# A change to a kernel

A Trainium2 kernel in Tile for eight cores. Each change is traced through the code before it is run; then its result is given, and at the end why.

## The reference

~~~python
import numpy as np
import jax
import jax.numpy as jnp
def _softmax(x, axis=-1):
    return jax.nn.softmax(x, axis=axis)
def _gelu(x):
    return jax.nn.gelu(x, approximate=True)
def _silu(x):
    return jax.nn.silu(x)
def _sigmoid(x):
    return jax.nn.sigmoid(x)
def _layernorm(x, axis=-1, eps=1e-05):
    m = jnp.mean(x, axis=axis, keepdims=True)
    v = jnp.var(x, axis=axis, keepdims=True)
    return (x - m) / jnp.sqrt(v + eps)
def _scatter_add(tgt, idx, src, axis=0):
    return tgt.at[idx].add(src)
def _segment_sum(src, seg, n):
    return jax.ops.segment_sum(src, seg, n)
kernel_name = 'mk_seq_postln_d1_jaxref_r8_803af0'
def setup_float32(seed: int=0):
    np.random.seed(seed)
    _w = jnp.asarray
    def _L0_attn_setup():
        import jax, jax.numpy as jnp
        import numpy as np
        NUM_HEADS = 16
        HIDDEN = 128
        HEAD_DIM = HIDDEN // NUM_HEADS
        def _rope_cos_sin(S, head_dim):
            inv = 1.0 / 10000.0 ** (jnp.arange(0, head_dim, 2, dtype=jnp.float32) / head_dim)
            t = jnp.arange(S, dtype=jnp.float32)
            ang = jnp.outer(t, inv)
            return (jnp.cos(ang), jnp.sin(ang))
        def _apply_rope(x, cos, sin):
            B, S, nh, hd = x.shape
            xr = x[..., 0::2]
            xi = x[..., 1::2]
            c = cos[None, :, None, :]
            s = sin[None, :, None, :]
            or_ = xr * c - xi * s
            oi_ = xr * s + xi * c
            return jnp.stack([or_, oi_], axis=-1).reshape(B, S, nh, hd)
        key = jax.random.key(0)
        k1, k2, k3, k4, k5 = jax.random.split(key, 5)
        std = 1.0 / np.sqrt(HIDDEN)
        return {'x': jax.random.normal(k1, (2, 256, HIDDEN), dtype=jnp.float32), 'wq': jax.random.normal(k2, (HIDDEN, HIDDEN), dtype=jnp.float32) * std, 'wk': jax.random.normal(k3, (HIDDEN, HIDDEN), dtype=jnp.float32) * std, 'wv': jax.random.normal(k4, (HIDDEN, HIDDEN), dtype=jnp.float32) * std, 'wo': jax.random.normal(k5, (HIDDEN, HIDDEN), dtype=jnp.float32) * std}
    _L0_attn_in = _L0_attn_setup()
    def _L0_ffn_setup():
        import jax, jax.numpy as jnp
        import numpy as np
        key = jax.random.key(0)
        kx, kw = jax.random.split(key)
        x = jax.random.normal(kx, (32, 512, 128), dtype=jnp.float32)
        weight = jax.random.normal(kw, (128, 128), dtype=jnp.float32) * 0.01
        return {'x': x, 'weight': weight}
    _L0_ffn_in = _L0_ffn_setup()
    _d = {'L0_attn_x': _L0_attn_in['x'], 'L0_attn_wq': _L0_attn_in['wq'], 'L0_attn_wk': _L0_attn_in['wk'], 'L0_attn_wv': _L0_attn_in['wv'], 'L0_attn_wo': _L0_attn_in['wo'], 'L0_ffn_weight': _L0_ffn_in['weight']}
    _x0 = _d['L0_attn_x']
    _d['L0_attn_x'] = jax.random.normal(jax.random.fold_in(jax.random.key(0), 1), (16, 512, 128), dtype=_x0.dtype)
    del _x0
    return _d
def reference_float32(L0_attn_x, L0_attn_wq, L0_attn_wk, L0_attn_wv, L0_attn_wo, L0_ffn_weight):
    def _L0_attn_ref(x, wq, wk, wv, wo):
        import jax, jax.numpy as jnp
        import numpy as np
        NUM_HEADS = 16
        HIDDEN = 128
        HEAD_DIM = HIDDEN // NUM_HEADS
        def _rope_cos_sin(S, head_dim):
            inv = 1.0 / 10000.0 ** (jnp.arange(0, head_dim, 2, dtype=jnp.float32) / head_dim)
            t = jnp.arange(S, dtype=jnp.float32)
            ang = jnp.outer(t, inv)
            return (jnp.cos(ang), jnp.sin(ang))
        def _apply_rope(x, cos, sin):
            B, S, nh, hd = x.shape
            xr = x[..., 0::2]
            xi = x[..., 1::2]
            c = cos[None, :, None, :]
            s = sin[None, :, None, :]
            or_ = xr * c - xi * s
            oi_ = xr * s + xi * c
            return jnp.stack([or_, oi_], axis=-1).reshape(B, S, nh, hd)
        B, S, H = x.shape
        nh, hd = (NUM_HEADS, HEAD_DIM)
        xq = jnp.einsum('bsh,oh->bso', x, wq).reshape(B, S, nh, hd)
        xk = jnp.einsum('bsh,oh->bso', x, wk).reshape(B, S, nh, hd)
        xv = jnp.einsum('bsh,oh->bso', x, wv).reshape(B, S, nh, hd)
        cos, sin = _rope_cos_sin(S, hd)
        xq = _apply_rope(xq.astype(jnp.float32), cos, sin).astype(x.dtype)
        xk = _apply_rope(xk.astype(jnp.float32), cos, sin).astype(x.dtype)
        scores = jnp.einsum('bqhd,bkhd->bhqk', xq, xk) / np.sqrt(hd)
        probs = jax.nn.softmax(scores.astype(jnp.float32), axis=-1).astype(xq.dtype)
        out = jnp.einsum('bhqk,bkhd->bqhd', probs, xv).reshape(B, S, nh * hd)
        return jnp.einsum('bso,ho->bsh', out, wo)
    def _L0_ffn_ref(x, weight):
        import jax, jax.numpy as jnp
        import numpy as np
        b_weight = jnp.sign(weight)
        return jnp.einsum('bsi,oi->bso', x, b_weight)
    x = L0_attn_x
    x = _layernorm(x + _L0_attn_ref(x, L0_attn_wq, L0_attn_wk, L0_attn_wv, L0_attn_wo), axis=-1)
    x = _layernorm(x + _L0_ffn_ref(x, L0_ffn_weight), axis=-1)
    return x
_drawn_inputs = setup_float32
def setup_float32(seed=0):
    import zlib
    import numpy as np
    out = dict(_drawn_inputs(seed))
    spreads = {}
    factors = {}
    for name, (base, spread) in spreads.items():
        noise = np.random.default_rng([zlib.crc32(name.encode()), seed]).standard_normal(out[name].shape)
        drawn = base * np.exp(spread * noise) if base else spread * noise
        out[name] = jnp.asarray(drawn.astype(out[name].dtype))
    for name, factor in factors.items():
        out[name] = (out[name] * factor).astype(out[name].dtype)
    return out
def setup_inputs():
    return {k: jnp.asarray(v).astype(jnp.bfloat16) for k, v in setup_float32(0).items()}
def reference(**inputs):
    out = reference_float32(**{k: v.astype(jnp.float32) for k, v in inputs.items()})
    return jax.tree.map(lambda v: v.astype(jnp.bfloat16), out)
~~~

## The kernel

This version passes the check below.

~~~python
from contextlib import ExitStack
import ml_dtypes
import numpy as np
import concourse.bass as bass
from concourse import mybir
F32 = mybir.dt.float32
BF16 = mybir.dt.bfloat16
I32 = mybir.dt.int32
ALU = mybir.AluOpType
ACTF = mybir.ActivationFunctionType
AX = mybir.AxisListType
ENG = mybir.EngineType
S = 512
H = 128
NH = 16
HD = 8
EPS = 1e-5
GRP = 3
EARLY = (2, 2, 2, 2)
SHORT = 38
WARM = (2,)
BLOCKS = [(0, 0, 256), (0, 256, 256), (1, 0, 256), (1, 256, 128), (1, 384, 96), (1, 480, 32)]
LAST = len(BLOCKS) - 1
NP = 16
LIMIT = 70.0
def input_shard_spec():
    return {"L0_attn_x": (("core_a", "core_b", "hbm"), None, None)}
def _consts():
    o = np.arange(128)
    inv = 1.0 / 10000.0 ** (np.arange(0, HD, 2, dtype=np.float32) / HD)
    ang = np.outer(inv[(o % HD) // 2], np.arange(S, dtype=np.float32))
    cos = np.cos(ang)
    sin = np.sin(ang) * np.where(o % 2 == 0, -1.0, 1.0)[:, None]
    kmask = np.zeros((128, 4), np.float32)
    hsum = np.zeros((128, NH), np.float32)
    for r in range(128):
        kmask[r, (r % 32) // 8] = 1.0
        hsum[r, r // 8] = 1.0
    bf = lambda v: np.ascontiguousarray(np.concatenate(v, axis=1).astype(ml_dtypes.bfloat16))
    return bf([cos[:, :256], sin[:, :256], kmask, hsum]), bf([cos[:, 256:], sin[:, 256:]])
def kernel(tc, ins, outs):
    nc = tc.nc
    x, wq, wk, wv, wo, wf = (ins[k] for k in ("L0_attn_x", "L0_attn_wq", "L0_attn_wk", "L0_attn_wv", "L0_attn_wo", "L0_ffn_weight"))
    out = outs[0]
    c0, c1 = _consts()
    c0_d = nc.inline_tensor(c0, "cst_0")
    c1_d = nc.inline_tensor(c1, "cst_1")
    scale = float(1.0 / np.sqrt(HD))
    with ExitStack() as es:
        cst = es.enter_context(tc.sbuf_pool(name="cst", bufs=1))
        work = es.enter_context(tc.sbuf_pool(name="work", bufs=2))
        pp = es.enter_context(tc.sbuf_pool(name="pp", bufs=NP))
        es.enter_context(tc.manual_schedule(engines={ENG.PE, ENG.Activation, ENG.DVE, ENG.SP, ENG.Pool}))
        c0_t = cst.tile([128, c0.shape[1]], BF16, name="c0_t")
        c1_t = cst.tile([128, c1.shape[1]], BF16, name="c1_t")
        w_t = {n: cst.tile([128, 128], BF16, name=f"w_{n}") for n in ("q", "k", "v", "o", "f")}
        x_t = cst.tile([128, 2, 4, H], BF16, name="x_t")
        x0 = x[0].rearrange("(p t) h -> p t h", t=4)
        nc.sync.dma_start(out=x_t[0:72, 0], in_=x0[0:72])
        nc.sync.dma_start(out=w_t["k"][:], in_=wk[:, :])
        nc.gpsimd.dma_start(out=w_t["q"][:], in_=wq[:, :])
        nc.sync.dma_start(out=c0_t[:], in_=c0_d[:, :])
        nc.sync.dma_start(out=x_t[72:128, 0], in_=x0[72:128])
        nc.sync.dma_start(out=c1_t[:], in_=c1_d[:, :])
        nc.sync.dma_start(out=x_t[:, 1], in_=x[1].rearrange("(p t) h -> p t h", t=4))
        nc.sync.dma_start(out=w_t["v"][:], in_=wv[:, :])
        nc.sync.dma_start(out=w_t["o"][:], in_=wo[:, :])
        nc.sync.dma_start(out=w_t["f"][:], in_=wf[:, :])
        tabs = [[c0_t[:, 0:256], c0_t[:, 256:512]], [c1_t[:, 0:256], c1_t[:, 256:512]]]
        kmask = c0_t[:, 512:516]
        hsum = c0_t[:, 516:532]
        ident_t = cst.tile([128, 128], BF16, name="ident_t")
        swap_t = cst.tile([128, 128], BF16, name="swap_t")
        ones_t = cst.tile([128, 128], BF16, name="ones_t")
        nhalf = cst.tile([128, 2], F32, name="nhalf")
        eps2 = cst.tile([128, 1], F32, name="eps2")
        slow = cst.tile([128, 256], mybir.dt.int16, name="slow")
        vpad = cst.tile([128, 2, 4, NH, 32], BF16, name="vpad")
        zero = cst.tile([128, 256], BF16, name="zero")
        ident, swap = ident_t[:], swap_t[:]
        one_t = cst.tile([128, 1], BF16, name="one_t")
        nc.vector.memset(one_t[:], 1.0)
        nc.vector.memset(ones_t[:], 1.0)
        nc.gpsimd.affine_select(out=ident_t[:], in_=ones_t[:], compare_op=ALU.is_equal, fill=0.0, base=0, pattern=[[-1, 128]], channel_multiplier=1)
        nc.scalar.preload_act_table_set("natural_log_exp_and_others")
        iv = ident_t[:].rearrange("p (i two) -> p i two", two=2)
        sv = swap_t[:].rearrange("p (i two) -> p i two", two=2)
        nc.vector.tensor_copy(out=sv[:, :, 0], in_=iv[:, :, 1])
        nc.vector.tensor_copy(out=sv[:, :, 1], in_=iv[:, :, 0])
        nc.gpsimd.memset(nhalf[:], -0.5)
        nc.gpsimd.memset(eps2[:], EPS * EPS)
        every = [cst.tile([min(128, qn), qn * 1024 // min(128, qn)], BF16, name=f"every{i}") for i, (_, _, qn) in enumerate(BLOCKS)]
        cc = es.enter_context(tc.collective(replica_groups=[list(range(8))], shared_outs=[e[:] for e in every], sems=len(BLOCKS)))
        vp = vpad[:].rearrange("p b k (g i) c -> p (b k) g i c", i=2)
        def ready_vpad(b):
            nc.gpsimd.memset(vpad[:, b], 0.0)
            nc.gpsimd.memset(vp[:, 4 * b:4 * b + 4, :, 0, 16:17], 1.0)
            nc.gpsimd.memset(vp[:, 4 * b:4 * b + 4, :, 1, 24:25], 1.0)
        ready_vpad(0)
        wT = cst.tile([128, 5, 128], BF16, name="wT")
        wT0 = cst.tile([128, 2, 128], BF16, name="wT0")
        nc.vector.memset(wT0[:], 0.0)
        xT = cst.tile([128, 2, S], BF16, name="xT")
        q_t = cst.tile([128, 2, S], BF16, name="q_t")
        k_t = cst.tile([128, 2, S], BF16, name="k_t")
        kz = cst.tile([128, 4, 2, S], BF16, name="kz")
        sq = cst.tile([128, 2, 2, S], BF16, name="sq")
        def mask(b, sl, a):
            nc.vector.tensor_scalar(kz[:, a, b, sl], k_t[:, b, sl], kmask[:, a:a + 1], None, ALU.mult)
        h0, h1, full = slice(0, 256), slice(256, 512), slice(0, 512)
        pools = ExitStack()
        pstb = pools.enter_context(tc.psum_pool(name="pstb", bufs=1, side="right"))
        with ExitStack() as first:
            pst = first.enter_context(tc.psum_pool(name="pst", bufs=1))
            wps = [pst.tile([128, 128], BF16, name=f"wps{i}") for i in range(2)]
            wpk = pst.tile([128, 128], BF16, name="wpk", tag="pj2")
            pj = {i: pstb.tile([128, 256], F32, name=f"pj{i}") for i in (3, 0, 1)}
            xh0 = [pstb.tile([128, 2, 64], BF16, name=f"xh{i}", tag=f"xh{i}") for i in range(2)]
            def busy(n, i=3):
                nc.tensor.matmul(pj[i][:, 0:n], lhsT=one_t[:].to_broadcast([128, 128]), rhs=one_t[:].to_broadcast([128, n]), start=True, stop=True, skip_group_check=True)
            for n in [256] * 8 + [192]:
                busy(n)
            def xT_dst(hf):
                return xT[:, 0, 256 * hf:256 * hf + 256].rearrange("h (p t) -> h t p", t=4)
            def proj(i, w):
                nc.tensor.matmul(pj[i][:], lhsT=w, rhs=xT[:, 0, h0], start=True, stop=True)
            for t in range(4):
                nc.tensor.transpose(xh0[t // 2][:, t % 2], x_t[0:64, 0, t], ident_t[0:64, 0:64])
            nc.tensor.transpose(wps[0][:], w_t["k"][:], swap)
            nc.tensor.transpose(wpk[:], w_t["k"][:], ident)
            nc.vector.tensor_copy(out=xT_dst(0)[:, 0:2], in_=xh0[0][:])
            nc.scalar.copy(out=xT_dst(0)[:, 2:4], in_=xh0[1][:])
            nc.tensor.transpose(wps[1][:], w_t["q"][:], swap)
            wpq = pstb.tile([128, 128], BF16, name="wpq", tag="xh0")
            nc.tensor.transpose(wpq[:], w_t["q"][:], ident)
            for m, src in ((1, wps[0]), (0, wpk)):
                nc.vector.tensor_copy(out=wT0[:, m].rearrange("h (j c) -> h j c", j=4)[:, :, 0:8], in_=src[:].rearrange("h (j c) -> h j c", j=4)[:, :, 0:8])
            busy(96)
            nc.vector.tensor_copy(out=wT[:, 3], in_=wps[1][:])
            nc.scalar.copy(out=wT[:, 2], in_=wpq[:])
            nc.scalar.copy(out=wT[:, 0], in_=wpk[:])
            proj(1, wT0[:, 1])
            proj(0, wT0[:, 0])
            proj(3, wT[:, 3])
            pj[2] = pst.tile([128, 256], F32, name="pj2", tag="pj2")
            proj(2, wT[:, 2])
            ev = work.tile([128, 3, 2, 256], BF16, name="ev")
            ta = work.tile([128, 3, 256], BF16, name="ta")
            tb = work.tile([128, 3, 256], BF16, name="tb")
            nc.scalar.copy(out=ev[:, 0, 0], in_=pj[0][:])
            nc.scalar.copy(out=ev[:, 1, 0], in_=pj[2][:])
            nc.scalar.copy(out=wT[:, 1], in_=wps[0][:])
            nc.vector.tensor_mul(tb[:, 0], pj[1][:], tabs[0][1])
            nc.vector.tensor_mul(tb[:, 1], pj[3][:], tabs[0][1])
            nc.vector.tensor_mul(ta[:, 0], ev[:, 0, 0], tabs[0][0])
            nc.vector.tensor_mul(ta[:, 1], ev[:, 1, 0], tabs[0][0])
            nc.vector.tensor_add(kz[:, 0, 0, h0], ta[:, 0], tb[:, 0])
            nc.vector.tensor_add(q_t[:, 0, h0], ta[:, 1], tb[:, 1])
            xh0 = [pstb.tile([128, 2, 64], BF16, name=f"xg{i}", tag=f"xh{i}") for i in range(2)]
            for t in range(4):
                nc.tensor.transpose(xh0[t // 2][:, t % 2], x_t[64:128, 0, t], ident_t[64:128, 64:128])
            nc.scalar.copy(out=xT_dst(1)[:, 0:2], in_=xh0[0][:])
            nc.scalar.copy(out=xT_dst(1)[:, 2:4], in_=xh0[1][:])
            proj(0, wT[:, 0])
            proj(1, wT[:, 1])
            nc.scalar.copy(out=ev[:, 2, 0], in_=pj[0][:])
            nc.scalar.copy(out=ev[:, 2, 1], in_=pj[1][:])
            nc.vector.tensor_mul(ta[:, 2], ev[:, 2, 0], tabs[0][0])
            nc.vector.tensor_mul(tb[:, 2], ev[:, 2, 1], tabs[0][1])
            nc.vector.tensor_add(k_t[:, 0, h0], ta[:, 2], tb[:, 2])
            mask(0, h0, 1)
        ready_vpad(1)
        nc.gpsimd.memset(zero[:], 0.0)
        nc.gpsimd.memset(slow[:], 0)
        ps0 = es.enter_context(tc.psum_pool(name="ps0", bufs=1))
        pools.close()
        ps1 = es.enter_context(tc.psum_pool(name="ps1", bufs=1))
        pacc = es.enter_context(tc.psum_pool(name="pacc", bufs=1))
        pm = es.enter_context(tc.psum_pool(name="pm", bufs=1))
        warm = list(WARM)
        def rope_half(dst, n, b, hf, bank):
            sl = (h0, h1)[hf]
            pa = bank([128, 2, 256], F32)
            for _ in range(warm.pop(0) if warm else 0):
                nc.tensor.matmul(pa[:].rearrange("p m c -> p (m c)"), lhsT=one_t[:].to_broadcast([128, 128]), rhs=one_t[:].to_broadcast([128, 512]), start=True, stop=True, skip_group_check=True)
            for m in range(2):
                nc.tensor.matmul(pa[:, m], lhsT=wT[:, n + m], rhs=xT[:, b, sl], start=True, stop=True, skip_group_check=True)
            t1 = work.tile([128, 2, 256], BF16, name="t1")
            for m in range(2):
                nc.vector.tensor_mul(t1[:, m], pa[:, m], tabs[hf][m])
            nc.vector.tensor_add(dst[:, b, sl], t1[:, 0], t1[:, 1])
        def square(eng, n, b):
            src = (q_t, k_t)[n]
            eng.tensor_tensor(out=sq[:, n, b], in0=src[:, b], in1=src[:, b], op=ALU.mult)
        def wv_t(bank):
            t = bank([128, 1024], BF16)
            nc.tensor.transpose(t[:, 0:128], w_t["v"][:], ident)
            nc.vector.tensor_copy(out=wT[:, 4], in_=t[:, 0:128])
        def x1_t(bank):
            t = bank([128, 1024], BF16)
            for i in range(4):
                nc.tensor.transpose(t[:, i * 128:(i + 1) * 128], x_t[:, 1, i], ident)
            nc.vector.tensor_copy(out=xT[:, 1].rearrange("h (p t) -> h t p", t=4), in_=t[:, 0:512].rearrange("h (t p) -> h t p", t=4))
        def vproj(b, bank):
            pv = bank([128, S], F32)
            for kt in range(4):
                nc.tensor.matmul(pv[:, kt * 128:(kt + 1) * 128], lhsT=xT[:, b, kt * 128:(kt + 1) * 128], rhs=wT[:, 4], start=True, stop=True, skip_group_check=True)
            for i in range(2):
                src = pv[:].rearrange("p (g i d) -> p g i d", i=2, d=8)[:, :, i]
                dst = vpad[:, b].rearrange("p k (g i) c -> p (k g) i c", i=2)[:, :, i, 8 * i:8 * i + 8]
                nc.vector.tensor_copy(out=dst, in_=src)
        r1 = cst.tile([128, 2, 128], BF16, name="r1")
        r2 = cst.tile([128, 2, 128], BF16, name="r2")
        mT = cst.tile([128, 128], BF16, name="mT")
        wop = cst.tile([128, 2, 4, 32], BF16, name="wop")
        mm = cst.tile([128, 128], BF16, name="mm")
        cen = cst.tile([128, 128], BF16, name="cen")
        def ffn_a():
            s1 = work.tile([128, 128], BF16, name="s1")
            s2 = work.tile([128, 128], BF16, name="s2")
            nc.gpsimd.tensor_single_scalar(s1[:], w_t["f"][:], 0.0, ALU.is_gt)
            nc.gpsimd.tensor_single_scalar(s2[:], w_t["f"][:], 0.0, ALU.is_lt)
            nc.gpsimd.tensor_tensor(out=s1[:], in0=s1[:], in1=s2[:], op=ALU.subtract)
            nc.gpsimd.memset(wop[:], 0.0)
            nc.gpsimd.tensor_copy(out=wop[:, :, :, 0:16], in_=w_t["o"][:].rearrange("h (j p c) -> h p j c", p=2, c=16))
            nc.gpsimd.tensor_tensor(out=mT[:], in0=s1[:], in1=ident, op=ALU.add)
        def ffn_b(bank):
            nc.gpsimd.tensor_scalar(cen[:], ident, -1.0 / 128.0, None, ALU.add)
            nc.gpsimd.tensor_scalar(r1[:, 1], ident, -1.0 / 128.0, float(np.sqrt(EPS)), ALU.add, ALU.mult)
            pt = bank([128, S], F32)
            nc.tensor.matmul(pt[:, 0:128], lhsT=mT[:], rhs=cen[:], start=True, stop=True)
            nc.vector.tensor_copy(out=mm[:], in_=pt[:, 0:128])
        def ffn_c(bank):
            pg = bank([128, S], F32)
            nc.tensor.matmul(pg[:, 0:128], lhsT=cen[:], rhs=mm[:], start=True, stop=True)
            nc.vector.tensor_copy(out=r1[:, 0], in_=pg[:, 0:128])
        def ffn_d(bank):
            ph = bank([128, S], F32)
            nc.tensor.matmul(ph[:, 0:256], lhsT=w_t["o"][:], rhs=r1[:].rearrange("p a c -> p (a c)"), start=True, stop=True)
            nc.vector.tensor_copy(out=r2[:].rearrange("p a c -> p (a c)"), in_=ph[:, 0:256])
        gst = {}
        def guard_a(bank):
            pn = bank([128, 2, 8, NH], F32)
            for n in range(2):
                for t in range(8):
                    nc.tensor.matmul(pn[:, n, t], lhsT=sq[:, n, t // 4, (t % 4) * 128:(t % 4 + 1) * 128], rhs=hsum, start=True, stop=True, skip_group_check=True)
            nm = work.tile([128, 2, NH], BF16, name="nm")
            nc.vector.tensor_reduce(out=nm[:], in_=pn[:].rearrange("p n t h -> p n h t"), axis=AX.X, op=ALU.max)
            gst["nm"] = nm
        def guard_b(bank):
            pt = bank([128, 2, 128], BF16)
            for n in range(2):
                nc.tensor.transpose(pt[0:NH, n], gst["nm"][:, n], ident)
            m2 = work.tile([128, 2], F32, name="m2")
            nc.vector.tensor_reduce(out=m2[0:NH], in_=pt[0:NH], axis=AX.X, op=ALU.max)
            m1 = work.tile([128, 1], F32, name="m1")
            big = work.tile([128, 1], BF16, name="big")
            nc.vector.tensor_tensor(out=m1[0:NH], in0=m2[0:NH, 0:1], in1=m2[0:NH, 1:2], op=ALU.mult)
            nc.vector.tensor_scalar(m1[0:NH], m1[0:NH], (LIMIT / scale) ** 2, None, ALU.is_le)
            nc.vector.tensor_scalar(big[0:NH], m1[0:NH], -1.0, 1.0, ALU.mult, ALU.add)
            gst["big"] = big
        flag = cst.tile([1, 1], I32, name="flag")
        def guard_c(bank):
            pf = bank([128, S], F32)
            nc.tensor.matmul(pf[0:1, 0:1], lhsT=gst["big"][0:NH], rhs=ones_t[0:NH, 0:1], start=True, stop=True)
            nc.vector.tensor_copy(out=flag[:], in_=pf[0:1, 0:1])
        def slow_softmax():
            onT_slow = cst.tile([128, 2, 2 * S], BF16, name="onT_slow")
            woT = cst.tile([128, 2, 128], BF16, name="sl_woT")
            qs = cst.tile([128, 128], BF16, name="sl_q")
            kr = cst.tile([128, S], BF16, name="sl_kr")
            km = cst.tile([128, 1], F32, name="sl_km")
            vs = cst.tile([128, 4, 4, 16], BF16, name="sl_v")
            pq = cst.tile([128, S], BF16, name="sl_p")
            pqT = cst.tile([128, 4, 128], BF16, name="sl_pT")
            mx = cst.tile([128, 1], F32, name="sl_m")
            sm = cst.tile([128, 1], F32, name="sl_s")
            o64 = cst.tile([128, 4, 16], BF16, name="sl_o64")
            on = cst.tile([128, 128], BF16, name="sl_on")
            nc.vector.memset(onT_slow[:], 0.0)
            osl = onT_slow[:].rearrange("p n s -> p (n s)")
            va = vpad[:].rearrange("p b k (j a) c -> p b k j a c", a=4)
            with tc.For_i(0, 4, 1) as a, tc.For_i(0, 8, 1) as bt:
                b = bt // 4
                nc.vector.tensor_copy(out=qs[:], in_=q_t[:].rearrange("p b s -> p (b s)")[:, bass.ds(bt * 128, 128)])
                nc.vector.tensor_copy(out=km[:], in_=kmask[:, bass.ds(a, 1)])
                nc.vector.tensor_copy(out=kr[:], in_=k_t[:].rearrange("p b s -> p (b s)")[:, bass.ds(b * 512, 512)])
                nc.vector.tensor_scalar(kr[:], kr[:], km[:], None, ALU.mult)
                nc.vector.tensor_copy(out=vs[:], in_=va[:, bass.ds(b, 1), :, :, bass.ds(a, 1), 0:16].rearrange("p n k j m c -> p (n k) (j m) c"))
                for j in range(4):
                    rows = slice(32 * j, 32 * j + 32)
                    sp = pm.tile([128, 512], F32, name="sl_sp", tag="M")
                    nc.tensor.matmul(sp[:], lhsT=qs[rows, :], rhs=kr[rows], start=True, stop=True)
                    nc.vector.tensor_reduce(out=mx[:], in_=sp[:], axis=AX.X, op=ALU.max)
                    nc.vector.tensor_scalar(mx[:], mx[:], -scale, None, ALU.mult)
                    nc.scalar.activation(pq[:], sp[:], ACTF.Exp, bias=mx[:], scale=scale, accum_out=sm[:])
                    pt = pm.tile([128, 4, 128], BF16, name="sl_pt", tag="M")
                    for kt in range(4):
                        nc.tensor.transpose(pt[:, kt], pq[:, kt * 128:(kt + 1) * 128], ident)
                    nc.vector.tensor_copy(out=pqT[:], in_=pt[:])
                    av = pm.tile([128, 16], F32, name="sl_av", tag="M")
                    for kt in range(4):
                        nc.tensor.matmul(av[:], lhsT=pqT[:, kt], rhs=vs[:, kt, j], start=kt == 0, stop=kt == 3)
                    nc.vector.reciprocal(sm[:], sm[:])
                    nc.vector.tensor_scalar(o64[:, j], av[:], sm[:], None, ALU.mult)
                nc.vector.memset(on[:], 0.0)
                nc.vector.tensor_copy(out=on[:].rearrange("p (j c) -> p j c", j=4)[:, :, 0:16], in_=o64[:])
                pt = pm.tile([128, 1024], BF16, name="sl_ot", tag="M")
                nc.tensor.transpose(pt[:, 0:128], on[:], ident)
                ot = osl[:, bass.ds((a // 2) * 1024 + bt * 128, 128)]
                nc.vector.tensor_tensor(out=ot, in0=ot, in1=pt[:, 0:128], op=ALU.add)
            for p in range(2):
                pt = pm.tile([128, 1024], BF16, name="sl_wo", tag="M")
                nc.tensor.transpose(pt[:, 0:128], wop[:, p].rearrange("h j c -> h (j c)"), ident)
                nc.vector.tensor_copy(out=woT[:, p], in_=pt[:, 0:128])
            with tc.For_i(0, 2, 1) as b:
                ph = pm.tile([128, 512], F32, name="sl_h", tag="M")
                for p in range(2):
                    nc.vector.tensor_copy(out=kr[:], in_=osl[:, bass.ds(p * 1024 + b * 512, 512)])
                    nc.tensor.matmul(ph[:], lhsT=woT[:, p], rhs=kr[:], start=p == 0, stop=p == 1)
                xb = xT[:].rearrange("p b s -> p (b s)")[:, bass.ds(b * 512, 512)]
                nc.vector.tensor_tensor(out=xb, in0=xb, in1=ph[:], op=ALU.add)
            nc.vector.memset(slow[:], -1)
            nc.vector.memset(q_t[:], 0.0)
            for b in range(2):
                for i in range(2):
                    nc.vector.memset(vpad[:, b].rearrange("p k (g i) c -> p (k g) i c", i=2)[:, :, i, 8 * i:8 * i + 8], 0.0)
        def guard():
            fv = nc.values_load(flag[0:1, 0:1], min_val=0, max_val=NH)
            with tc.If(fv > 0):
                slow_softmax()
        groups = []
        steps = {}
        def emit(grp, width):
            for c, pieces in enumerate(grp):
                col = 0
                for key, a, j, kt, qs, n in pieces:
                    steps.setdefault(key, []).append((len(groups), c, col, a, j, kt, qs - BLOCKS[key[0]][1], n))
                    col += n
            groups.append((grp, width))
        seq = []
        for blk, (b, q0, qn) in enumerate(BLOCKS[:-2]):
            nk = 512 // qn
            order = [(a, kp) for kp in range(4 // nk) for a in range(4)] if blk == 0 else [(a, kp) for a in range(4) for kp in range(4 // nk)]
            for a, kp in order:
                for j in range(4):
                    seq.append([((blk, a, kp), a, j, nk * kp + h, q0, qn) for h in range(nk)])
        A, B = LAST - 1, LAST
        (b, qa, na), (_, qb, nb) = BLOCKS[A], BLOCKS[B]
        FIRST = 12
        def bank_a(a, j):
            return [((A, a, 0), a, j, kt, qa, na) for kt in range(4)]
        def bank_b(j):
            return [((B, 0 if 4 * a + kt < FIRST else 1, 0), a, j, kt, qb, nb) for a in range(4) for kt in range(4)]
        for a in range(4):
            seq.insert(len(seq) - 16 + 4 * a + EARLY[a], bank_a(a, 3) + bank_b(3)[4 * a:4 * a + 4])
        while seq:
            n = 2 if len(groups) == SHORT else GRP
            emit(seq[:n], 512)
            seq = seq[n:]
        for a in range(4):
            emit([bank_a(a, j) for j in range(3)], 4 * na)
        emit([bank_b(j)[:FIRST] for j in range(3)], nb * FIRST)
        emit([bank_b(j)[FIRST:] for j in range(3)], nb * (16 - FIRST))
        G = len(groups)
        quads = sorted(steps)
        done_at = {key: max(t[0] for t in steps[key]) for key in quads}
        ptiles = {}
        acc = {}
        def scores(g):
            sp = (ps0, ps1)[g % 2].tile([128, GRP, 512], F32, name="sp", tag="S")
            p = pp.tile([128, GRP, 512], BF16, name="p", tag="P")
            ptiles[g] = p
            grp, width = groups[g]
            for h in range(16):
                for c, pieces in enumerate(grp):
                    if h >= len(pieces):
                        continue
                    key, a, j, kt, q0, n = pieces[h]
                    b = BLOCKS[key[0]][0]
                    col = sum(t[-1] for t in pieces[:h])
                    rows = slice(32 * j, 32 * j + 32)
                    nc.tensor.matmul(sp[:, c, col:col + n], lhsT=kz[rows, a, b, kt * 128:(kt + 1) * 128], rhs=q_t[rows, b, q0:q0 + n], start=True, stop=True, skip_group_check=True)
            n = len(grp)
            nc.scalar.activation(p[:, 0:n, 0:width], sp[:, 0:n, 0:width], ACTF.Exp, scale=scale)
        def av(key):
            blk = key[0]
            b, q0, qn = BLOCKS[blk]
            if blk not in acc:
                acc[blk] = pacc.tile([128, 2 * qn], F32, name="acc", tag="A")[:]
            for g, c, col, a, j, kt, q, n in sorted(steps[key], key=lambda t: (t[3], t[5], t[4])):
                dst = acc[blk].rearrange("p (a q) -> p a q", a=2)[32 * j:32 * j + 32, a // 2]
                pt = ptiles[g][:, c, col:col + n]
                vt = vpad[:, b, kt, 4 * j + a]
                flags = dict(start=a % 2 == 0 and kt == 0, stop=a % 2 == 1 and kt == 3, skip_group_check=True, tile_position=(0, 32 * j))
                if blk == LAST:
                    nc.tensor.matmul(dst, lhsT=pt, rhs=vt, **flags)
                else:
                    nc.tensor.matmul(dst[:, q:q + n], lhsT=vt, rhs=pt, **flags)
        class Norm:
            def __init__(self, blk, name, transposed=False):
                self.n = n = BLOCKS[blk][2] // 32
                self.acc = acc[blk].rearrange("p (a q) -> p a q", a=2)
                if transposed:
                    self.tt = self.acc.unsqueeze(2)
                else:
                    self.tt = work.tile([128, 2, n, 32], F32, name=f"tt{name}")[:]
                self.rec = work.tile([128, 2, n, 2], F32, name=f"rec{name}")
                self.pad = work.tile([128, n, 32], BF16, name=f"pad{name}")
                self.onT = work.tile([128, 32 * n], BF16, name=f"onT{name}")
            def t1(self, ps_):
                nc.vector.transpose(out=self.tt[:, ps_].rearrange("p a n c -> p (a n c)"), in_=self.acc[:, ps_].rearrange("p a q -> p (a q)"))
            def inv(self, ps_):
                nc.vector.reciprocal(self.rec[:, ps_], self.tt[:, ps_, :, 16:32:8])
            def mul(self, p):
                nc.vector.tensor_mul(
                    self.pad[:, :, 16 * p:16 * p + 16].rearrange("p n (i d) -> p n i d", i=2),
                    self.tt[:, p, :, 0:16].rearrange("p n (i d) -> p n i d", i=2),
                    self.rec[:, p].unsqueeze(3).to_broadcast([128, self.n, 2, 8]),
                )
            def t2(self):
                nc.vector.transpose(out=self.onT[:], in_=self.pad[:].rearrange("p n c -> p (n c)"))
        both = slice(0, 2)
        def send(k, res):
            b, q0, qn = BLOCKS[k]
            recv = cc.sems[k]
            ev = every[k][:]
            inc = cc.remote_dma_broadcast_einops(ev, res, remote_sem=recv, repeat="R (a t) f -> S (R a) (t f)", sizes={"t": 8})
            cc.wait_inc(recv, inc, acquire=[ev])
            ov = out.rearrange("(r b) s h -> b r s h", b=2)[b][:, q0:q0 + qn].rearrange("r (a t) h -> r a (t h)", a=ev.shape[0] // 8)
            nc.sync.dma_start(out=ov, in_=ev)
        def post_stages(blk):
            b, q0, qn = BLOCKS[blk]
            T = qn // 128
            tk = {}
            nm = Norm(blk, str(qn))
            onT = nm.onT
            nm.t1(both)
            def s_b():
                assert guard_done[0]
                nm.inv(both)
                nm.mul(0)
                nm.mul(1)
                nm.t2()
                if blk < 2:
                    nc.vector.copy_predicated(onT[:], slow[:], zero[:])
            def s_x(t):
                if t == 0:
                    tk["u"] = pm.tile([128, T, 2, 128], F32, name="u", tag="M")
                    tk["st6"] = work.tile([128, T, 6], F32, name="st6")
                    tk["mv"] = work.tile([128, T, 2], F32, name="mv")
                o2 = tk["u"][:, t].rearrange("p a c -> p (a c)")
                nc.tensor.matmul(o2, lhsT=xT[:, b, q0 + t:q0 + qn:T], rhs=r1[:].rearrange("p a c -> p (a c)"), start=True, stop=False, skip_group_check=True)
            def s_e(t):
                u, st6, mv = tk["u"], tk["st6"], tk["mv"]
                o2 = u[:, t].rearrange("p a c -> p (a c)")
                nc.tensor.matmul(o2, lhsT=onT[:, t::T], rhs=r2[:].rearrange("p a c -> p (a c)"), start=False, stop=True, skip_group_check=True)
                nc.vector.bn_stats(st6[:, t], o2)
                nc.vector.bn_aggr(mv[:, t], st6[:, t])
                if t < T - 1:
                    return
                uc = work.tile([128, T, 128], F32, name="uc")
                nc.vector.tensor_copy(out=uc[:], in_=u[:, :, 0])
                tk["uc"] = uc
                if T > 1:
                    s_v()
            def s_v():
                vv = work.tile([128, T], F32, name="vv")
                rs = work.tile([128, T], F32, name="rs")
                nc.vector.tensor_scalar(vv[:], tk["mv"][:, :, 1], 2.0, EPS * EPS, ALU.mult, ALU.add)
                nc.gpsimd.tensor_tensor(out=rs[:], in0=vv[:], in1=nhalf[:, 0:T], op=ALU.pow)
                tk["rs"] = rs
            def s_f():
                uc, rs = tk["uc"], tk["rs"]
                res = cst.tile([128, T, 128], BF16, name=f"res{blk}")
                for t in range(T):
                    nc.vector.tensor_scalar(res[:, t], uc[:, t], rs[:, t:t + 1], None, ALU.mult)
                send(blk, res[:].rearrange("p t c -> p (t c)"))
            st = [(0, (0.75 if blk < 2 else 0.45) + 0.5 * T, 0, 0, 0, s_b)]
            if T == 1:
                return [s_b, lambda: s_x(0), lambda: s_e(0), s_v, s_f]
            def s_xe(t):
                s_x(t)
                s_e(t)
            for t in range(T):
                st.append((0.43, 0.5 if t < T - 1 else 0.7 + 0.2 * T, 0, t == 0, t == T - 1, lambda t=t: s_xe(t)))
            st.append((0, 0.2 * T, 0, 0, 0, s_f))
            return st
        us = {}
        def early(k):
            b, q0, qn = BLOCKS[k]
            if k == LAST:
                us[k] = (ps0, ps1)[G % 2].tile([128, GRP, 512], F32, name="ul1", tag="S")[0:qn, 0, 0:256]
            else:
                us[k] = pm.tile([128, 256], F32, name="ul0", tag="M")[0:qn]
            nc.tensor.matmul(us[k], lhsT=xT[:, b, q0:q0 + qn], rhs=r1[:].rearrange("p a c -> p (a c)"), start=True, stop=False, skip_group_check=True)
        def proj(k, nm):
            nc.tensor.matmul(us[k], lhsT=nm.onT[:], rhs=r2[:].rearrange("p a c -> p (a c)"), start=False, stop=True, skip_group_check=True)
        def finish(k):
            u, n = us[k], BLOCKS[k][2]
            usq = work.tile([n, 256], BF16, name=f"usq{k}")
            var = work.tile([n, 1], F32, name=f"varl{k}")
            ln = work.tile([n, 1], F32, name=f"lnl{k}")
            rs = work.tile([n, 1], F32, name=f"rsl{k}")
            nc.scalar.activation(usq[:], u, ACTF.Square, scale=float(np.sqrt(1.0 / 128.0)), accum_out=var[:])
            nc.scalar.activation(ln[:], var[:], ACTF.Ln, bias=eps2[0:n])
            nc.scalar.activation(rs[:], ln[:], ACTF.Exp, scale=-0.5)
            res = cst.tile([n, 128], BF16, name=f"resl{k}")
            if k == LAST:
                nc.scalar.activation(res[:], u[:, 0:128], ACTF.Copy, scale=rs[:])
            else:
                nc.vector.tensor_scalar(res[:], u[:, 0:128], rs[:], None, ALU.mult)
            send(k, res[:])
        def pool_mask(hf):
            for a in range(4):
                sl = (h0, h1)[hf]
                nc.gpsimd.tensor_scalar(kz[:, a, 1, sl], k_t[:, 1, sl], kmask[:, a:a + 1], None, ALU.mult)
        def bank_m(shape, dt):
            return pm.tile(shape, dt, name="bm", tag="M")
        def bank_a(shape, dt):
            return pacc.tile(shape, dt, name="ba", tag="A")
        def many(f, *fs):
            def run(bank):
                f(bank)
                for g in fs:
                    g()
            return run
        def rope(*a):
            return lambda bank: rope_half(*a, bank)
        def masks(*ms):
            return lambda: [mask(*m) for m in ms]
        def sqr(eng, n, b):
            return lambda: square(eng, n, b)
        setup = [
            (0.427, 0.70, 0.40, 0, 2, many(rope(k_t, 0, 0, 1), masks((0, h0, 2)))),
            (0.427, 0.65, 0.40, 0, 4, many(x1_t, masks((0, h0, 3), (0, h1, 0)))),
            (0.11, 0.15, 0.20, 0, 5, many(wv_t, ffn_a, masks((0, h1, 1)), sqr(nc.gpsimd, 1, 0))),
            (0.427, 0.70, 0.40, 0, 7, many(rope(k_t, 0, 1, 0), masks((0, h1, 2)))),
            (0.427, 0.70, 0.40, 0, 8, many(rope(k_t, 0, 1, 1), sqr(nc.gpsimd, 1, 1), masks((0, h1, 3)))),
            (0.427, 0.70, 0.20, 0, 20, rope(q_t, 2, 1, 0)),
            (0.427, 0.70, 0.20, 0, 20, many(rope(q_t, 2, 1, 1), sqr(nc.gpsimd, 0, 1))),
            (0.427, 0.70, 0.53, 0, 9, many(rope(q_t, 2, 0, 1), sqr(nc.vector, 0, 0))),
            (0.427, 0.70, 0, 0, 20, lambda bank: vproj(0, bank)),
            (0.427, 0.70, 0, 0, 20, lambda bank: vproj(1, bank)),
            (0.43, 0.40, 0, 0, 20, guard_a),
            (0.11, 0.25, 0, 0, 20, ffn_b),
            (0.213, 0.40, 0.55, 0, 20, guard_b),
            (0.11, 0.15, 0, 0, 20, ffn_c),
            (0.03, 0.10, 0, 1, 20, many(guard_c, lambda: pool_mask(0), lambda: pool_mask(1))),
            (0.427, 0.65, 0, 0, 20, ffn_d),
        ]
        AV_ROOM = 0.3
        TWO = 10
        GC = 14
        need = {i: (t[3], t[4]) for i, t in enumerate(setup)}
        setup = [(pe, d1, d2, 1, 1, f) for pe, d1, d2, _, _, f in setup]
        todo = list(quads)
        clk = {"pe": 0.0, "dve": 0.0, "m": 0.0, "a": 0.0, "acc": 0.0}
        end = {-2: 0.0, -1: 0.0}
        chains = [[0.0, list(setup)]]
        guard_at = [None]
        guard_done = [False]
        mode = [""]
        def pe_cost(kind, base):
            return base + (0.109 if mode[0] != kind else 0.0)
        def which(chain):
            n = len(need) - len(chain[1])
            if chain is chains[0] and n < TWO and clk["a"] < clk["m"]:
                return "a"
            return "m"
        def run_stage(chain):
            setting = chain is chains[0]
            n = len(need) - len(chain[1])
            k = which(chain)
            pe, d1, d2, use, free, f = chain[1].pop(0)
            if pe:
                clk["pe"] = max(clk["pe"], chain[0], clk[k] if use else 0.0) + pe_cost("F", pe)
                mode[0] = "F"
            if setting:
                f(bank_a if k == "a" else bank_m)
            else:
                f()
            clk["dve"] = max(clk["dve"], clk["pe"] + 0.2 if pe else chain[0]) + d1
            if use:
                clk[k] = 1e9
            if free:
                clk[k] = clk["dve"] + 0.1
            clk["dve"] += d2
            if setting:
                chain[0] = 0.0
                if n == TWO - 1:
                    clk["acc"] = clk["dve"] + 0.2
                if n == GC:
                    guard_at[0] = clk["dve"] + 0.4
                elif n + 1 in need and need[n + 1][0]:
                    chain[0] = clk["dve"] + 0.2
            else:
                chain[0] = clk["dve"] + 0.2
                nxt = chain[1][0] if chain[1] else None
                if nxt and not nxt[0]:
                    chain[0] += 0.8
        nA = []
        late = []
        def after_av(key):
            blk = key[0]
            if blk == LAST - 1 and key[1] == 1:
                nA.append(Norm(blk, "A"))
                nA[0].t1(slice(0, 1))
                nA[0].inv(slice(0, 1))
                nA[0].mul(0)
            if blk == LAST - 2 and key == (blk, 3, 0):
                late.extend(post_stages(blk))
            elif blk < LAST - 2 and quads[quads.index(key) + 1][0] != blk:
                clk["dve"] = max(clk["dve"], clk["pe"] + 0.2) + 0.7
                clk["acc"] = clk["dve"] + 0.2
                chains.append([clk["dve"] + 0.25, post_stages(blk)])
        def s_cost(g):
            return {512: 0.427, 384: 0.32}.get(groups[g][1], 0.25)
        TAIL = 3
        def av_ready(g):
            if len(todo) <= TAIL or len(need) - len(chains[0][1]) < TWO:
                return False
            blk, a, kp = todo[0]
            if a == 0 and clk["acc"] > clk["pe"]:
                return False
            return done_at[todo[0]] <= g - 2 and (blk < 2 or guard_done[0])
        by_hand = {G - 4: ["post", "post", (A, 0, 0)], G - 3: [(A, 1, 0)], G - 2: ["post", (A, 3, 0)], G - 1: []}
        for g in range(G):
            while chains[0][1] and need[len(need) - len(chains[0][1])][1] <= g:
                run_stage(chains[0])
            clk["pe"] = max(clk["pe"], end[g - 2] + 0.1) + pe_cost("S", s_cost(g))
            mode[0] = "S"
            scores(g)
            end[g] = max(end[g - 1], clk["pe"] + 0.2) + 0.051 + len(groups[g][0]) * groups[g][1] / 1200.0
            limit = end[g] - 0.32 - (s_cost(g + 1) if g + 1 < G else 0.0)
            if not guard_done[0] and guard_at[0] is not None and guard_at[0] <= clk["pe"] + 0.1:
                guard()
                guard_done[0] = True
                clk["pe"] += 1.0
                end[g] += 0.3
                continue
            if g in by_hand:
                for what in by_hand[g]:
                    if what == "post":
                        late.pop(0)()
                    else:
                        while todo[0] <= what:
                            q = todo.pop(0)
                            av(q)
                            after_av(q)
                continue
            while True:
                done = False
                for chain in chains[:1] + chains[:0:-1]:
                    if not chain[1]:
                        continue
                    pe, d1, d2, use, free, f = chain[1][0]
                    if chain[0] <= clk["pe"] + 0.05 and (not use or clk[which(chain)] <= clk["pe"] + 0.05) and (pe == 0 or clk["pe"] + pe_cost("F", pe) <= limit + (0 if chain is chains[0] else 0.03)):
                        run_stage(chain)
                        done = True
                        break
                if done:
                    continue
                cost = pe_cost("A", 0.427 if not todo or todo[0][0] < A else 0.32)
                if av_ready(g) and clk["pe"] + cost <= limit - (AV_ROOM if g < 36 else 0.0):
                    q = todo.pop(0)
                    clk["pe"] += cost
                    mode[0] = "A"
                    av(q)
                    after_av(q)
                    continue
                break
        assert guard_done[0]
        nA = nA[0]
        p1 = slice(1, 2)
        nA.t1(p1)
        late.pop(0)()
        nA.inv(p1)
        nA.mul(1)
        early(A)
        for q in todo:
            av(q)
        nA.t2()
        nB = Norm(B, "B", transposed=True)
        nB.inv(both)
        nB.mul(0)
        nB.mul(1)
        late.pop(0)()
        assert len(todo) == 2 and not late and not any(chain[1] for chain in chains)
        nB.t2()
        proj(A, nA)
        early(B)
        proj(B, nB)
        finish(A)
        finish(B)
~~~

## The check

Each version is built for the chip and then run in the instruction-level simulator with its race detector on. The run must end, and the outputs must be finite and agree with the reference within bounds. A version can fail by a data race, a semaphore race, a deadlock, NaN or inf, wrong values, a read of memory that it has not written, or a refusal by the build. The simulator fills memory that was never written with NaN and refuses most reads of bytes that still belong to an earlier tile. Tile gives a tile its slot at its first write; tiles of one tag take their slots in the order in which the code first writes them, while other ready work may be reordered; a deadlock over slots is found when the kernel is built. The race detector takes semaphore waits and drains, with what follows from them, as order. Queue order serves between TensorE's matmuls and transposes, except in the row-tile case below; on another engine it does not order a compute instruction's write after an earlier compute instruction's read, whatever the distance. It also counts as data races, when nothing orders them, two engines on one PSUM bank and 32-partition quadrant, reads included; two matmuls from different row tiles of one tiling mode into one bank and quadrant; and two Pool instructions in which different Q7 cores both read or both write the same 16 partitions, the cores being counted from each operand's start partition. A wait on an engine's compute instruction covers its earlier compute instructions. Most reads of SBUF or PSUM bytes last written under another tensor's name are refused, padding included.

## Change 1, to the kernel above

~~~diff
--- before.py
+++ after.py
@@ -144,6 +144,7 @@
             proj(3, wT[:, 3])
             pj[2] = pst.tile([128, 256], F32, name="pj2", tag="pj2")
             proj(2, wT[:, 2])
+            busy(160, 1)
             ev = work.tile([128, 3, 2, 256], BF16, name="ev")
             ta = work.tile([128, 3, 256], BF16, name="ta")
             tb = work.tile([128, 3, 256], BF16, name="tb")
@@ -162,6 +163,7 @@
             nc.scalar.copy(out=xT_dst(1)[:, 0:2], in_=xh0[0][:])
             nc.scalar.copy(out=xT_dst(1)[:, 2:4], in_=xh0[1][:])
             proj(0, wT[:, 0])
+            busy(128, 1)
             proj(1, wT[:, 1])
             nc.scalar.copy(out=ev[:, 2, 0], in_=pj[0][:])
             nc.scalar.copy(out=ev[:, 2, 1], in_=pj[1][:])
~~~

### Trace

1. The hunks.
   - Hunk 1 adds `busy(160, 1)` after `proj(2, wT[:, 2])`: a TensorE write into `pj[1][:, 0:160]`, operands `one_t`.
   - Hunk 2 adds `busy(128, 1)` between `proj(0, wT[:, 0])` and `proj(1, wT[:, 1])` in the second-half section: a write into `pj[1][:, 0:128]`.
   - No pool, tag, semaphore or shape changes.

2. Legality. `busy(n, i=3)` runs `nc.tensor.matmul(pj[i][:, 0:n], lhsT=one_t...[128, 128], rhs=one_t...[128, n], start=True, stop=True, ...)`. `pj[1]` is `[128, 256]` F32 from `pstb`, made in `for i in (3, 0, 1)`, so 160 and 128 columns fit in one bank. `one_t` is set by `nc.vector.memset(one_t[:], 1.0)` long before. The operands are those of the warm-up calls, with another output tile. The build has no visible ground for refusal.

3. The value written. The contraction runs over 128 partitions of 1.0 times 1.0, so each written element is 128.0. With `start=True` the matmul overwrites; the Trainium skill's PSUM page says `first_mm` clears the bank's bits, not its data, and then overwrites the output elements. Columns 160 to 255 keep what was there.

4. Is `pj[1]` live at hunk 1? In code order its accesses are:
   - `proj(1, wT0[:, 1])` writes all 256 columns: the swapped K projection for head slot 0.
   - `busy(160, 1)` overwrites columns 0:160 with 128.
   - `nc.vector.tensor_mul(tb[:, 0], pj[1][:], tabs[0][1])` reads all 256 columns.

   No reader stands between the first two. Dependencies follow code order, so VectorE waits for the busy matmul. TensorE matmuls complete in program order, so the overwrite surely lands after the projection. Nothing is unordered here, hence no race, but the data read is the filler. The projection is lost in 160 columns.

5. What follows. `tb[:, 0]` in columns 0:160 is 128 times signed sin. Then `nc.vector.tensor_add(kz[:, 0, 0, h0], ta[:, 0], tb[:, 0])` stores it in `kz`, slot a=0, batch 0. `wT0` kept only 8 of every 32 columns, so the other 24 rows were to be zero; the filler sets all 32 rows. Does a later write mend it? `mask(0, h0, 1)` and the setup's masks write a=1, 2, 3 for `h0`; a=0 is rewritten only for `h1`. So `kz[:, 0, 0, 0:160]` stays wrong.

6. Size of the scores. Block 0, a=0 multiplies `kz[rows, 0, 0, 0:128]`, and 128:256 for kt=1, by `q_t[rows, 0, ...]` over 32 rows. Inputs are normal and weights scaled by 1/sqrt(128), so q entries are near unit size. At key 100 the sines are about -0.51, -0.54, 0.84 and 0.10; each frequency has two rows, in four heads. The sum of squares is about 4 × 2 × 1.27 = 10, so the score has a spread near 128 × 3.2 = 400, and after `scale` = 0.354 near 143.

7. Is that finite after `ACTF.Exp`? fp32 exp overflows above about 88.7. With a spread near 143 over thousands of query-key pairs, a large part of the positive ones exceed it. `p` then holds inf. In `av`, inf meets the zero padding of `vpad`, giving NaN; the denominators become inf or NaN as well.

8. Does the guard divert this? `square` reads `q_t` and `k_t`, not `kz`. `k_t[:, 0, h0]` comes from `ev[:, 2]`, the later projections. `flag` therefore stays as before, and the fast path keeps the inf. The only `copy_predicated` for block 0 is governed by `slow`, zero unless the slow path runs.

9. Hunk 2. Its busy write follows the `tb[:, 0]` read of `pj[1]`, a write after read on two engines that Tile orders. Then `proj(1, wT[:, 1])` with `start=True` overwrites all 256 columns before `nc.scalar.copy(out=ev[:, 2, 1], in_=pj[1][:])`. The filler is never read here; this one is harmless.

10. Weighing. Hunk 2 closes on the full rewrite by `proj(1, wT[:, 1])`. Hunk 1 destroys a live projection on every schedule. Wrong finite keys come first, but they drive exp past fp32 range in block 0 itself, so the forecast is inf in the probabilities and NaN behind it, rather than only finite wrong values.

Verdict before the run: it produces NaN or inf (chance of passing: 2 in 100).

### Result

The version produced NaN or inf.

~~~text
concourse.bass_interp.WorkerFailure: Worker process crashed during simulation: 1 (exit code 1), 2 (exit code 1), 3 (exit code 1), 4 (exit code 1), 5 (exit code 1), 6 (exit code 1), 7 (exit code 1), 8 (exit code 1)
Worker 1 raised bass_rust.NonfiniteError: dt.float32@sp_261_set:[[1536, 128], [1, 1536]]_acted has 38125 nonfinite elements, 19.391377766927086%
(The other workers' errors are in this exception's `raised`, and on stderr.)
~~~

## Trying a fix

Step 4 found the fault. The message's float32 `_acted` tensor of 128 × 1536 matches the `ACTF.Exp` over `sp`, `GRP` × 512 = 1536 columns; 38125 of 196608 elements is its 19.39 per cent. The filler must follow the `tb[:, 0]` read of `pj[1]`.

~~~diff
--- before.py
+++ after.py
@@ -145,5 +145,4 @@
             pj[2] = pst.tile([128, 256], F32, name="pj2", tag="pj2")
             proj(2, wT[:, 2])
-            busy(160, 1)
             ev = work.tile([128, 3, 2, 256], BF16, name="ev")
             ta = work.tile([128, 3, 256], BF16, name="ta")
@@ -153,4 +152,5 @@
             nc.scalar.copy(out=wT[:, 1], in_=wps[0][:])
             nc.vector.tensor_mul(tb[:, 0], pj[1][:], tabs[0][1])
+            busy(160, 1)
             nc.vector.tensor_mul(tb[:, 1], pj[3][:], tabs[0][1])
             nc.vector.tensor_mul(ta[:, 0], ev[:, 0, 0], tabs[0][0])
~~~

`tb[:, 0]` now reads the projection, and Tile makes the filler wait for that read. The 128s are never read: `proj(1, wT[:, 1])` rewrites all 256 columns. The new TensorE wait closes no cycle, since the multiply needs only `proj(1, wT0[:, 1])`, the tables and earlier work. No bank or tile is added. A second fault hidden behind the inf is the small remaining risk. Chance of passing: 95 in 100.

The patched version passed the check.

The run confirms the reordering of the filler in the simulator; the patched version was not run on a chip. The patch cures the fault. It gives up the filler directly behind `proj(2, wT[:, 2])`: TensorE now reaches it and the transposes after it behind VectorE's read. "The filler must follow" is too strong: it could also stand before `proj(1, wT0[:, 1])`, which rewrites all 256 columns.

## Why change 1 failed

The deciding rule is Tile's: it keeps code order between a write and the reads and writes of the same bytes, so a reader gets the last write before it. The Trainium skill's PSUM page adds that a starting matmul overwrites. Before the change no write stood between `proj(1, wT0[:, 1])` and its only reader.

On a chip the same ordered overwrite spoils the keys, so results are harmed there too (not run).

The trace in hindsight. Step 4 decided it, and it holds. Step 6's arithmetic holds when recounted: the four squared sines sum to 1.27, and the spread is about 144. Step 5 is slightly false in "`kz[:, 0, 0, 0:160]` stays wrong": at key 0 the sine is 0, so `tb` is 0 either way and the wrong columns lie in 1:160. The result bears out step 7's overflow of exp. The NaN from inf times the zero padding, and the guard's silence in step 8, were not reached, since the simulation stopped first. Step 9's second `busy` stays in the patched version, which passed, and that supports its harmlessness.

To carry over. When a filler matmul is added into a PSUM tile in use, list that tile's last real write and its readers in code order: before any later reader takes a column that the filler wrote, another write must have overwritten that column. A filler after the last reader of all, or ahead of a starting matmul that covers its columns with no reader in between, meets this.
